# A change to a kernel

A Trainium2 kernel in raw Bass. Each change is traced through the code before it is run; then its result is given, and at the end why.

## The inputs

The reference program's inputs, by name, type and shape:

~~~text
x: float32 [8, 128, 512]
ctx_4096: float32 [8, 128, 512]
pos_BxS2: int32 [8, 128]
mask_BxSxS2_bk0: bool [8, 128, 128]
mask_Bx1x4096_ff1: float32 [8, 1, 512]
mask_BxSxS2_ik0: int32 [8, 128, 128]
L0_xattn_position_bias: float32 [32, 128, 128]
L0_xattn_ln_weight: float32 [512]
L0_xattn_w_q: float32 [4096, 512]
L0_xattn_w_k: float32 [4096, 512]
L0_xattn_w_v: float32 [4096, 512]
L0_xattn_w_out: float32 [512, 4096]
L0_ffn_W_base: float32 [512, 512]
L0_ffn_b_base: float32 [512]
L0_ffn_W_router: float32 [8, 512]
L0_ffn_b_router: float32 [8]
L0_ffn_lora_A: float32 [8, 512, 16]
L0_ffn_lora_B: float32 [8, 16, 512]
L1_xattn_Wq: float32 [64, 128]
L1_xattn_bq: float32 [64]
L1_xattn_Wk: float32 [64, 128]
L1_xattn_bk: float32 [64]
L1_xattn_Wv: float32 [64, 128]
L1_xattn_bv: float32 [64]
L1_xattn_Wo: float32 [128, 64]
L1_xattn_bo: float32 [128]
L1_ffn_weight: int8 [512, 512]
L1_ffn_weight_scales: float16 [512]
L1_ffn_bias: float16 [1, 512]
L2_xattn_Wq: float32 [512, 4096]
L2_xattn_Wk: float32 [512, 1024]
L2_xattn_Wv: float32 [512, 1024]
L2_xattn_Wo: float32 [4096, 512]
L2_ffn_w1: float32 [1376, 512]
L2_ffn_w2: float32 [1376, 512]
L2_ffn_w3: float32 [512, 1376]
L3_xattn_Wq: float32 [512, 4096]
L3_xattn_Wk: float32 [512, 1024]
L3_xattn_Wv: float32 [512, 1024]
L3_xattn_Wo: float32 [4096, 512]
L3_xattn_q_norm_w: float32 [128]
L3_xattn_k_norm_w: float32 [128]
L3_ffn_A_w: float32 [512, 512]
L3_ffn_B_w: float32 [512, 512]
L3_ffn_Wq_w: float32 [16, 512]
L3_ffn_keys: float32 [64, 16]
~~~

## The kernel

This version passes the check below. Parts that the changes do not touch are left out, as marked.

~~~python
import math
from contextlib import ExitStack
import numpy as np
import concourse.bass as bass
from concourse import mybir
F32 = mybir.dt.float32
F32R = mybir.dt.float32r
BF16 = mybir.dt.bfloat16
F16 = mybir.dt.float16
I32 = mybir.dt.int32
I8 = mybir.dt.int8
U8 = mybir.dt.uint8
ALU = mybir.AluOpType
ACT = mybir.ActivationFunctionType
AX = mybir.AxisListType
P = 128
NB = 8
D = 512
DC = D // P
NT = NB * P
BANK = 512
H = 32
HI, LO = 0, 1
PASSES = ((HI, HI), (HI, LO), (LO, HI))
NEG = -1.0e30
# ... lines 26 to 33 left out
class Steps:
    def __init__(self, engine, sem, base=0):
        self.engine, self.sem, self.base, self.n = engine, sem, base, 0
    def mark(self, ins):
        ins.then_inc(self.sem, 1)
        self.n += 1
    def wait(self):
        self.engine.wait_ge(self.sem, self.base + self.n)
class Stage:
    def __init__(self, nc, name):
        self.nc, self.name, self.ctx, self.sems = nc, name, ExitStack(), []
    def sem(self, name):
        s = self.nc.alloc_semaphore(name=f"{self.name}_{name}")
        self.sems.append(s)
        return s
    def sb(self, name, shape, dt=F32):
        return self.ctx.enter_context(self.nc.sbuf_tensor(f"{self.name}_{name}", shape, dt))
    def ps(self, name, shape, dt=F32):
        return self.ctx.enter_context(self.nc.psum_tensor(f"{self.name}_{name}", shape, dt))
# ... lines 53 to 56 left out
def mm3(nc, out, lhs, rhs, first=True, last=True):
    for i, (a, b) in enumerate(PASSES):
        ins = nc.tensor.matmul(out, lhs(a), rhs(b), start=first and i == 0, stop=last and i == 2)
    return ins
def load_stage(nc, x, ident, ctx_t, x_in, ident_in, ctxt_in):
    st = Stage(nc, "load")
    raw = st.sb("ctx_raw", [P, DC, NT])
    loaded, ctx_loaded = st.sem("loaded"), st.sem("ctx_loaded")
# ... lines 65 to 111 left out
def norm_stage(nc, name, x, ident, h_t, lnw_in=None):
    st = Stage(nc, name)
# ... lines 114 to 117 left out
    h_ready, tp_ready, hi_done, lo_done, own = (st.sem(n) for n in ("h_ready", "tp_ready", "hi_done", "lo_done", "own"))
# ... lines 119 to 127 left out
    src = h2 if rms else h
# ... lines 129 to 204 left out
        self.before = g * per + n if n or not isinstance(g, int) else g * per
        self.through = g * per + (n + 1)
        self.slot = n % 2
        self.turn = g * (per // 2) + (n // 2 + 1)
# ... lines 209 to 213 left out
        self.rope, self.qknorm, self.out_every, self.scale = rope, qknorm, out_every, scale
        self.groups = H // hpg
        self.kvh = hpg if own_kv else 1
        self.keys = kvb * P
# ... lines 218 to 237 left out
        for head in (0, 1):
# ... lines 239 to 276 left out
def attention_stage(nc, plan, x, ident, ctx_t, h_t, pieces_in, mask_in=None, bias_in=None, rope_sb=None, kq_norm_in=None):
    st = Stage(nc, plan.name)
    hpg, keys, kvh, kvb = plan.hpg, plan.keys, plan.kvh, plan.kvb
# ... lines 280 to 284 left out
    wo = st.sb("wo", [P, 2, 2, D], F32R)
# ... lines 286 to 296 left out
    top = st.sb("top", [P, 2, NB])
# ... lines 298 to 303 left out
        mask = words[:, :, :] if mask_in.shape[2] == P else words[:, :, :].bitcast(U8)
# ... lines 305 to 307 left out
        bias = st.sb("bias", [P, NB, P])
# ... lines 309 to 332 left out
    ptr = st.ps("ptr", [P, 2, BANK])
# ... lines 334 to 336 left out
     t_ready, t_hi, t_used, o_ready, o_hi, o_used, own, pool_set, pool_own) = (st.sem(n) for n in (
         "split_done", "a_ready", "a_hi", "a_used", "s_ready", "shift_ready", "exp_done",
         "inv_ready", "norm_done", "t_ready", "t_hi", "t_used", "o_ready", "o_hi", "o_used", "own",
         "pool_set", "pool_own"))
# ... lines 341 to 362 left out
    def body(engine, emit):
        with engine.Fori(0, NG - 1) as g:
            emit(g, False)
        emit(NG - 1, True)
    with nc.Block() as block:
# ... lines 368 to 546 left out
            def values(o):
                for key in plan.v_keys():
                    out = tile_of_a(o.a[key])
                    for i in range(plan.v_per):
                        n = key[1] * plan.v_per + i
                        b, src = n // kvb, (ctx_t, h_t)[n % kvb]
                        for c in range(DC):
                            ins = mm3(nc, out[:, i * plan.vcols:(i + 1) * plan.vcols],
                                      lambda p: src[:, p, c, b * P:(b + 1) * P],
                                      lambda p: wv[:, p, c, :, :], c == 0, c == DC - 1)
                    ins.then_inc(a_ready, 1)
# ... lines 558 to 567 left out
            def transpose(j, head, t):
                pe.wait_ge(norm_done, head * 2 + (t * 2 // NS + 1))
                flat = prob[:, j % 2, :, :].rearrange("p b k -> p (b k)")
                pe.wait_ge(t_used, head * NS + (t + 1))
                for i in range(4):
                    ins = nc.tensor.transpose(ptr[:, t % 2, i * P:(i + 1) * P],
                                              flat[:, t * BANK + i * P:t * BANK + (i + 1) * P], ident[:, :])
                ins.then_inc(t_ready, 1)
# ... lines 576 to 632 left out
                    def scores(tiles):
                        score_tiles((j + 1) % 2, kv_head, head + 1, tiles)
# ... lines 635 to 717 left out
            def keys_hi(o):
                for key in plan.k_keys():
                    dst = kt[:, key[1], HI, key[2] * BANK:(key[2] + 1) * BANK]
                    (rotated_hi if rope else hi)(o, key, dst)
# ... lines 722 to 731 left out
            def values_hi(o):
                for key in plan.v_keys():
                    blocks = slice(key[1] * plan.v_per, (key[1] + 1) * plan.v_per)
                    hi(o, key, v[:, HI, blocks, :].rearrange("p b n -> p (b n)"))
# ... lines 736 to 814 left out
        def _(dve):
            def lo(o, key, dst, hi_part, scale=None):
                dve.wait_ge(a_hi, o.hi[key].through)
                src = pa[:, o.a[key].slot, :]
# ... lines 819 to 823 left out
            def rotate(o, key):
                half = key[2]
                tile, cols = half + (2 if key[0] == "k" else 0), slice(half * BANK, (half + 1) * BANK)
                src = pa[:, o.a[key].slot, :]
# ... lines 828 to 850 left out
            def keys_lo(o):
                if rope:
                    for key in plan.k_keys():
                        rotate(o, key)
                for key in plan.k_keys():
                    cols = slice(key[2] * BANK, (key[2] + 1) * BANK)
                    (rotated_lo if rope else lo)(o, key, kt[:, key[1], LO, cols], kt[:, key[1], HI, cols])
            def joint_lo(o, key, steps):
# ... lines 859 to 865 left out
                src = pa[:, o.a[key].slot, :].rearrange("p (i w n) -> p i w n", i=2, w=2)
# ... lines 867 to 876 left out
            def values_lo(o):
                for key in plan.v_keys():
                    blocks = slice(key[1] * plan.v_per, (key[1] + 1) * plan.v_per)
                    lo(o, key, v[:, LO, blocks, :].rearrange("p b n -> p (b n)"),
                       v[:, HI, blocks, :].rearrange("p b n -> p (b n)"))
            def shifts(slot, head, tiles, steps):
# ... lines 883 to 893 left out
                for t in range(NS):
                    bs = slice(t * bps, (t + 1) * bps)
                    dve.wait_ge(s_ready, head * NS + (t + 1))
                    add = bias[:, bs, :] if biased else neg[:, bs, :]
# ... lines 898 to 1048 left out
def rope_stage(nc, cos, sin, pos_in, iota_in, tables_in):
    st = Stage(nc, "rope")
# ... lines 1051 to 1058 left out
    loaded, own, split_done, hot_ready, made, copied = (
        st.sem(n) for n in ("loaded", "own", "split_done", "hot_ready", "made", "copied"))
# ... lines 1061 to 1105 left out
def ffn0_stage(nc, x, ident, h_t, base_in, side_in, lora_b_in, b_base_in, b_router_in):
    st = Stage(nc, "f0")
# ... lines 1108 to 1133 left out
    with nc.Block() as block:
# ... lines 1135 to 1186 left out
        def _(dve):
# ... lines 1188 to 1220 left out
            steps.mark(nc.vector.reduce_sum(tau[:, :], sup[:, :, :], AX.X))
            steps.wait()
            steps.mark(nc.vector.scalar_tensor_tensor(tau[:, :], tau[:, :], -1.0, rcount[:, :], ALU.add, ALU.mult))
            steps.wait()
            steps.mark(nc.vector.tensor_tensor(z[:, :, :], z[:, :, :], tau[:, :, None].broadcast_to([P, NB, E0]), ALU.subtract))
# ... lines 1226 to 1230 left out
            gate = z[:, :, :].rearrange("p b e -> p (b e)")[:, :, None].broadcast_to([P, NB * E0, R0])
            nc.vector.tensor_tensor(lowr, lowr, gate, ALU.mult).then_inc(gate_ready, 1)
            dve.wait_ge(loaded, 48)
            for b in range(NB):
                steps.mark(nc.vector.tensor_tensor(x[:, b, :], x[:, b, :], b_base[:, :], ALU.add))
            for t in range(2):
                dve.wait_ge(tr_hi, t + 1)
                dst = gated[:, LO, 4 * t:4 * t + 4, :].rearrange("p b n -> p (b n)")
                hi = gated[:, HI, 4 * t:4 * t + 4, :].rearrange("p b n -> p (b n)")
                nc.vector.tensor_tensor(dst, p_tr[:, t, :], hi.bitcast(F32), ALU.subtract).then_inc(tr_lo, 1)
                steps.wait()
                for b in range(4 * t, 4 * t + 4):
                    dve.wait_ge(out_ready, b + 1)
                    nc.vector.tensor_tensor(x[:, b, :], p_out[:, b % 2, :], x[:, b, :], ALU.add).then_inc(out_used, 1)
            dve.wait_ge(out_used, NB)
    st.close()
DK = 64
PH = 8
DH = DK // PH
ROWS = 32
VC = 10
def norm_natural_stage(nc, name, x, h):
    st = Stage(nc, name)
    norm = Norm(st)
    own, done = st.sem("own"), st.sem("done")
    with nc.Block() as block:
        @block.gpsimd
        def _(pool):
            norm.set_half(nc)
            norm.rstd_on_gpsimd(nc, pool)
        @block.vector
        def _(dve):
            norm.stats_on_vector(nc, Steps(dve, own), x)
            dve.wait_ge(norm.rstd_ready, 1)
            for b in range(NB):
                norm.apply(nc, b, h[:, b, :], x).then_inc(done, 1)
            dve.wait_ge(done, NB)
    st.close()
def patch_attention_stage(nc, x, h, ident, ctx_in, mask_in, wqk_in, wv_in, wo_in, bqk_in, flag_in, bv_in, bo_in):
    st = Stage(nc, "a1")
    NP = D // P
    raw_w = st.sb("raw_w", [P, 4 * P + DK])
    w = st.sb("w", [P, 2, 4 * P + DK], F32R)
    raw_o = st.sb("raw_o", [DK, P])
    wo = st.sb("wo", [DK, 2, P], F32R)
    bqk = st.sb("bqk", [P, 4])
    flag = st.sb("flag", [P, 1])
    bv = st.sb("bv", [P, DK])
    bo = st.sb("bo", [P, 1])
    mask = st.sb("mask", [P, 2, D])
    keep = st.sb("keep", [P, D])
    gone = st.sb("gone", [P, D])
# ... lines 1283 to 1314 stand in the diff
            sp.dma_start(raw_w[:, 0:4 * P], wqk_in).then_inc(w_loaded, 16)
            sp.dma_start(raw_w[:, 4 * P:], wv_in).then_inc(w_loaded, 16)
            sp.dma_start(raw_o[:, :], wo_in).then_inc(w_loaded, 16)
            with nc.allow_non_contiguous_dma(reason="a few columns"):
                sp.dma_start(bqk[:, :], bqk_in).then_inc(w_loaded, 16)
# ... lines 1320 to 1409 stand in the diff
            steps.mark(nc.vector.tensor_copy(wo[:, HI, :], raw_o[:, :]))
            steps.mark(nc.vector.tensor_scalar(bqk[:, 0:2], bqk[:, 0:2], flag[:, 0:1], None, ALU.add))
# ... lines 1412 to 1509 stand in the diff
def ffn1_stage(nc, x, h, ident_bf, weight_in, scales_in, bias_in):
    st = Stage(nc, "f1")
    words = st.sb("words", [P, DC, D // 4], I32)
    w = st.sb("w", [P, DC, D], BF16)
    ws = st.sb("ws", [P, D], F16)
    bias = st.sb("bias", [P, D], F16)
    top = st.sb("top", [P, NB])
    scale = st.sb("scale", [P, NB])
    inv = st.sb("inv", [P, NB])
    step = st.sb("step", [P, 2, D])
    q = st.sb("q", [P, NB, D], BF16)
    qt = st.sb("qt", [P, 2, DC, P], BF16)
    y32 = st.sb("y32", [P, 2, D])
    y16 = st.sb("y16", [P, 2, D], F16)
    tp = st.ps("tp", [P, 2, 2 * BANK], BF16)
    acc = st.ps("acc", [P, 2, BANK])
    (loaded, w_ready, own, q_ready, tp_ready, qt_ready, acc_ready, y_ready, x_done) = (st.sem(n) for n in (
        "loaded", "w_ready", "own", "q_ready", "tp_ready", "qt_ready", "acc_ready", "y_ready", "x_done"))
    with nc.Block() as block:
        @block.sync
        def _(sp):
            sp.dma_start(words[:, :, :], weight_in.rearrange("(c p) n -> p c n", p=P)).then_inc(loaded, 16)
            sp.dma_start(ws[:, :], scales_in.rearrange("(o n) -> o n", o=1).broadcast_to([P, D])).then_inc(loaded, 16)
            sp.dma_start(bias[:, :], bias_in.broadcast_to([P, D])).then_inc(loaded, 16)
        @block.scalar
        def _(act):
            act.wait_ge(loaded, 48)
            nc.scalar.activation(w[:, :, :], words[:, :, :].bitcast(I8), ACT.Copy).then_inc(w_ready, 1)
            for b in range(NB):
# ... lines 1539 to 1541 left out
                nc.scalar.activation(qt[:, b % 2, :, :].rearrange("p c t -> p (c t)"), tp[:, b % 2, 0:D],
                                     ACT.Copy).then_inc(qt_ready, 1)
        @block.tensor
        def _(pe):
# ... lines 1546 to 1554 left out
            for b in range(NB):
# ... lines 1556 to 1558 left out
                if b >= 2:
                    pe.wait_ge(y_ready, b - 1)
# ... lines 1561 to 1564 left out
        def _(dve):
            steps = Steps(dve, own)
            for b in range(NB):
                steps.mark(nc.vector.tensor_reduce(top[:, b:b + 1], h[:, b, :], AX.X, ALU.max, apply_absolute_value=True))
            steps.wait()
            steps.mark(nc.vector.tensor_scalar(scale[:, :], top[:, :], 1.0 / 127.0, 1e-37, ALU.mult, ALU.max))
            steps.wait()
            steps.mark(nc.vector.reciprocal(inv[:, :], scale[:, :]))
# ... lines 1573 to 1579 left out
            dve.wait_ge(loaded, 48)
            for b in range(NB):
                dve.wait_ge(acc_ready, b + 1)
                nc.vector.tensor_tensor(y32[:, b % 2, :], acc[:, b % 2, :], ws[:, :], ALU.mult).then_inc(y_ready, 1)
                dve.wait_ge(y_ready, b + 1)
# ... lines 1585 to 1588 left out
                nc.vector.tensor_tensor(x[:, b, :], x[:, b, :], y16[:, b % 2, :], ALU.add).then_inc(x_done, 1)
            dve.wait_ge(x_done, NB)
    st.close()
NF4_PIECES = 3 * NH2 * D // (P * NF4_COLS)
def nf4_stage(nc, flat_in, rounded):
    st = Stage(nc, "nf4")
# ... lines 1595 to 1604 left out
    top = st.sb("top", [P, blocks])
# ... lines 1606 to 1612 left out
    loaded = [st.sem("loaded0"), st.sem("loaded1")]
    stored = [st.sem("stored0"), st.sem("stored1")]
    own, v_ready, t_ready, t_used, done, shifts_set = (
        st.sem(n) for n in ("own", "v_ready", "t_ready", "t_used", "done", "shifts_set"))
# ... lines 1617 to 1696 left out
def ffn2_stage(nc, x, ident, h_t, rounded):
    st = Stage(nc, "f2")
# ... lines 1699 to 1701 left out
    rows = st.sb("rows", [P, 2, 2, D])
# ... lines 1703 to 1708 left out
    ptr = st.ps("ptr", [P, 2, BANK])
    pg = st.ps("pg", [P, 2, BANK])
    pd = st.ps("pd", [P, 2, BANK])
    loaded = [st.sem("loaded0"), st.sem("loaded1")]
    (tr_ready, tr_hi, tr_used, g_ready, silu_done, a_done, g_used, a_hi, a_lo, d_ready, d_used, own) = (
        st.sem(n) for n in ("tr_ready", "tr_hi", "tr_used", "g_ready", "silu_done", "a_done", "g_used",
                            "a_hi", "a_lo", "d_ready", "d_used", "own"))
    turns = [(n, min(n * P, NH2 - P)) for n in range(HC2)]
    with nc.Block() as block:
# ... lines 1718 to 1730 left out
        def _(pe):
# ... lines 1732 to 1740 left out
            for n, start in turns:
                pe.wait_ge(loaded[n % 2], (n // 2 + 1) * 48)
                for which in range(3):
# ... lines 1744 to 1746 left out
                    for c in range(DC):
                        src = rows[:, n % 2, which, c * P:(c + 1) * P] if which < 2 else cols[:, n % 2, c, :]
# ... lines 1749 to 1829 left out
def ffn3_stage(nc, x, ident, h_t, a_in, b_in, router_in, keys_in):
    st = Stage(nc, "f3")
# ... lines 1832 to 1837 left out
    keys = st.sb("keys", [RD3, 2, E3], F32R)
# ... lines 1839 to 1851 left out
    ptr = st.ps("ptr", [P, 2, BANK])
    po = st.ps("po", [P, 2, BANK])
    (small_loaded, a_loaded, b_loaded, own, small_split, a_split, b_split, q_ready, q_hi, q_lo, s_ready, shift_ready,
     exp_done, z_ready, z_used, tr_ready, tr_hi, tr_used, o_ready, x_done) = (st.sem(n) for n in (
         "small_loaded", "a_loaded", "b_loaded", "own", "small_split", "a_split", "b_split", "q_ready", "q_hi", "q_lo",
         "s_ready", "shift_ready", "exp_done", "z_ready", "z_used", "tr_ready", "tr_hi", "tr_used", "o_ready", "x_done"))
# ... lines 1858 to 1994 left out
    st = Stage(nc, "store")
# ... lines 1996 to 2021 left out
    both = np.concatenate([freqs, freqs], axis=1)
# ... lines 2023 to 2025 left out
def program(nc, ins, out):
    rounded = nc.dram_tensor("nf4_rounded", (NF4_PIECES, P, NF4_COLS), F32, kind="Internal").ap()
    rounded_rows = rounded.rearrange("a p n -> (a p n)").rearrange("(r c) -> r c", c=D)
    with ExitStack() as ctx:
        def sb(name, shape, dt=F32):
            return ctx.enter_context(nc.sbuf_tensor(name, shape, dt))
        x = sb("x", [P, NB, D])
        ident = sb("ident", [P, P])
# ... lines 2034 to 2036 left out
        with nc.sbuf_tensor("h_t0", [P, 2, DC, NT], F32R) as h_t:
# ... lines 2038 to 2041 left out
        with nc.sbuf_tensor("h_nat", [P, NB, D], F32) as h:
# ... lines 2043 to 2046 left out
            with nc.sbuf_tensor("ident_bf", [P, P], BF16) as ident_bf:
# ... lines 2048 to 2056 left out
        with nc.sbuf_tensor("h_t1", [P, 2, DC, NT], F32R) as h_t:
            with nc.sbuf_tensor("cos", [P, NT], F32) as cos, nc.sbuf_tensor("sin", [P, NT], F32) as sin:
# ... lines 2059 to 2074 left out
    flag = np.zeros((4, ROWS), np.float32)
    flag[:, DH] = 1
    bqk = np.concatenate([spread(i["L1_xattn_bq"][:, None]), spread(i["L1_xattn_bk"][:, None])], 1)
# ... lines 2078 to 2102 left out
    arrays, ins = {}, {}
    for name, a in host_layout({k: np.asarray(v) for k, v in inputs.items()}).items():
        arrays[f"in_{name}"] = np.ascontiguousarray(a)
        ins[name] = nc.dram_tensor(f"in_{name}", a.shape, mybir.dt.from_np(a.dtype), kind="ExternalInput").ap()
# ... lines 2107 to 2109 left out
~~~

## The check

Each version is built for the chip and then run in the instruction-level simulator with its race detector on. The run must end, and the outputs must be finite and agree with the reference within bounds. A version can fail by a data race, a semaphore race, a deadlock, NaN or inf, wrong values, a read of memory that it has not written, or a refusal by the build. The simulator fills memory that was never written with NaN and refuses most reads of bytes that still belong to an earlier tile.

## Change 1, to the kernel above

~~~diff
--- before.py
+++ after.py
@@ -1283,32 +1283,50 @@
     hp = st.sb("hp", [P, 2, D], F32R)
     ctx = st.sb("ctx", [P, 2, D])
     cp = st.sb("cp", [P, 2, D], F32R)
-    q32 = st.sb("q32", [P, 4, D])
-    qp = st.sb("qp", [P, 2, 2, D], F32R)
-    kd = st.sb("kd", [P, 2, 2, NP, 4, P], F32R)
+    k32 = st.sb("k32", [P, 2, 2, D])
+    qp = st.sb("qp", [P, 2, 2, 2, D], F32R)
+    kd = st.sb("kd", [P, 2, 2, 2, 4, P], F32R)
     v32 = st.sb("v32", [P, NP, DK])
-    vp = st.sb("vp", [P, 2, NP, PH, VC], F32R)
+    vp = st.sb("vp", [P, 2, 2, NP, PH, VC], F32R)
     top = st.sb("top", [P, 2, PH])
     e = st.sb("e", [P, 2, PH, P])
     ep = st.sb("ep", [P, 2, 2, 4, P], F32R)
     rs = st.sb("rs", [P, PH])
     o32 = st.sb("o32", [P, 2, DK])
-    g32 = st.sb("g32", [DK, D])
-    gp = st.sb("gp", [DK, 2, D], F32R)
+    o_all = st.sb("o_all", [DK, NB, D])
+    gp = st.sb("gp", [DK, 2, 2, D], F32R)
     y = st.sb("y", [P, D])
     pj = st.ps("pj", [P, 2, BANK])
     psc = st.ps("psc", [P, 2, BANK])
     ptr = st.ps("ptr", [P, 2, BANK])
     pov = st.ps("pov", [P, BANK])
     pot = st.ps("pot", [P, BANK])
-    (w_loaded, w_split, own, split, pj_ready, pj_used, qkv_ready, sc_ready, sc_used, e_ready, exp_done, tr_ready,
-     tr_hi, tr_used, pv_ready, o_ready, ot_ready, g_ready, gs_ready, y_ready, x_done, ones_set, gone_ready, pool_own, o_seen) = (
-        st.sem(n) for n in (
-            "w_loaded", "w_split", "own", "split", "pj_ready", "pj_used", "qkv_ready", "sc_ready", "sc_used", "e_ready",
-            "exp_done", "tr_ready", "tr_hi", "tr_used", "pv_ready", "o_ready", "ot_ready", "g_ready", "gs_ready",
-            "y_ready", "x_done", "ones_set", "gone_ready", "pool_own", "o_seen"))
+    names = ("w_loaded w_split own split_hi split pj_ready pj_used q_hi k_ready kd_hi kd_lo v_ready vp_hi vp_ready "
+             "mask_ready sc_ready sc_used e_ready exp_done tr_ready tr_hi tr_used pv_ready o_ready o_seen ot_ready "
+             "ot_copied g_ready g_hi g_lo y_ready y_used x_done zeros_set pool_own kd_part mask_seen").split()
+    (w_loaded, w_split, own, split_hi, split, pj_ready, pj_used, q_hi, k_ready, kd_hi, kd_lo, v_ready, vp_hi, vp_ready,
+     mask_ready, sc_ready, sc_used, e_ready, exp_done, tr_ready, tr_hi, tr_used, pv_ready, o_ready, o_seen, ot_ready,
+     ot_copied, g_ready, g_hi, g_lo, y_ready, y_used, x_done, zeros_set, pool_own, kd_part, mask_seen) = (st.sem(n) for n in names)
     loaded = [st.sem("loaded0"), st.sem("loaded1")]
+    mask_again = [st.sem("mask_again0"), st.sem("mask_again1")]
     INV = 1.0 / math.sqrt(DH)
+    PJ = 5
+    LAST = NB * NP - 1
+    def wait(engine, sem, value):
+        if not (isinstance(value, int) and value <= 0):
+            engine.wait_ge(sem, value)
+    def body(engine, patch):
+        with engine.Fori(0, NB // 2 - 1) as g:
+            for slot in range(2):
+                for s in range(NP):
+                    patch(g * 2 + slot, slot, s, True, True)
+        for slot in range(2):
+            for s in range(NP):
+                patch(NB - 2 + slot, slot, s, slot == 0, False)
+    def rows(i):
+        return slice(ROWS * i, ROWS * (i + 1))
+    def slots(slot, s, ahead):
+        return (slot + (s + ahead) // NP) % 2, (s + ahead) % NP
     with nc.Block() as block:
         @block.sync
         def _(sp):
@@ -1320,90 +1338,219 @@
                 sp.dma_start(flag[:, :], flag_in).then_inc(w_loaded, 16)
                 sp.dma_start(bo[:, :], bo_in.rearrange("(p o) -> p o", o=1)).then_inc(w_loaded, 16)
             sp.dma_start(bv[:, :], bv_in.rearrange("(o n) -> o n", o=1).broadcast_to([P, DK])).then_inc(w_loaded, 16)
+            def load_mask(b, slot, sem):
+                sp.dma_start(mask[:, slot, :], mask_in[bass.ds(b, 1), :].broadcast_to([P, D])).then_inc(sem, 16)
             def load(b, slot):
-                sp.dma_start(mask[:, slot, :], mask_in[bass.ds(b, 1), :].broadcast_to([P, D])).then_inc(loaded[slot], 16)
+                load_mask(b, slot, loaded[slot])
                 sp.dma_start(ctx[:, slot, :], ctx_in[bass.ds(b, 1), :, :].rearrange("o p n -> p (o n)")
                              ).then_inc(loaded[slot], 16)
             load(0, 0)
             load(1, 1)
             with sp.Fori(0, NB // 2 - 1) as g:
                 for slot in range(2):
-                    sp.wait_ge(x_done, g * 2 + (slot + 1))
+                    sp.wait_ge(split, g * 4 + (2 * slot + 2))
+                    sp.wait_ge(mask_ready, g * 2 + (slot + 1))
                     load(g * 2 + (slot + 2), slot)
+            for b in range(NB):
+                sp.wait_ge(mask_ready, NB)
+                if b >= 2:
+                    sp.wait_ge(y_used, b - 1)
+                load_mask(b, b % 2, mask_again[b % 2])
         @block.gpsimd
         def _(pool):
-            nc.gpsimd.memset(kd[:, :, :, :, :, :].bitcast(F32), 0.0).then_inc(ones_set, 1)
-            nc.gpsimd.memset(vp[:, HI, :, :, DH:VC].bitcast(F32), 1.0).then_inc(ones_set, 1)
-            nc.gpsimd.memset(vp[:, LO, :, :, DH:VC].bitcast(F32), 0.0).then_inc(ones_set, 1)
+            nc.gpsimd.memset(kd[:, :, :, :, :, :].bitcast(F32), 0.0).then_inc(zeros_set, 1)
+            nc.gpsimd.memset(vp[:, :, HI, :, :, DH:VC].bitcast(F32), 1.0).then_inc(zeros_set, 1)
+            nc.gpsimd.memset(vp[:, :, LO, :, :, DH:VC].bitcast(F32), 0.0).then_inc(zeros_set, 1)
+            def masks(b, slot, turn):
+                pool.wait_ge(loaded[slot], turn * 32)
+                wait(pool, k_ready, b)
+                pool.sem_inc(mask_seen, 1)
+                steps = Steps(pool, pool_own, b * 2)
+                steps.mark(nc.gpsimd.tensor_scalar(keep[:, :], mask[:, slot, :], 0.0, 1.0, ALU.is_gt, ALU.mult))
+                steps.wait()
+                steps.mark(nc.gpsimd.tensor_scalar(gone[:, :], keep[:, :], 0.0, NEG, ALU.is_equal, ALU.mult))
+                steps.wait()
+                nc.gpsimd.tensor_tensor(gone[:, :], gone[:, :], flag[:, 0:1].broadcast_to([P, D]),
+                                        ALU.mult).then_inc(mask_ready, 1)
+            def keys_lo(n, pslot, bslot, s):
+                pool.wait_ge(kd_hi, n + 1)
+                for i in range(4):
+                    nc.gpsimd.tensor_tensor(
+                        kd[rows(i), pslot, LO, :, i, :], k32[rows(i), bslot, :, s * P:(s + 1) * P],
+                        kd[rows(i), pslot, HI, :, i, :].bitcast(F32), ALU.subtract).then_inc(kd_part, 1)
+                    pool.wait_ge(kd_part, n * 4 + (i + 1))
+                pool.sem_inc(kd_lo, 1)
+            def values_lo(b, slot):
+                pool.wait_ge(vp_hi, b + 1)
+                nc.gpsimd.tensor_tensor(
+                    vp[:, slot, LO, :, :, 0:DH].rearrange("p s h d -> p (s h) d"),
+                    v32[:, :, :].rearrange("p s (h d) -> p (s h) d", d=DH),
+                    vp[:, slot, HI, :, :, 0:DH].rearrange("p s h d -> p (s h) d").bitcast(F32),
+                    ALU.subtract).then_inc(vp_ready, 1)
+            pool.wait_ge(w_loaded, 7 * 16)
+            masks(0, 0, 1)
+            keys_lo(0, 0, 0, 0)
+            keys_lo(1, 1, 0, 1)
+            values_lo(0, 0)
+            masks(1, 1, 1)
+            def patch(b, slot, s, has1):
+                if has1 or s + 2 < NP:
+                    bslot, ahead = slots(slot, s, 2)
+                    keys_lo(b * NP + (s + 2), s % 2, bslot, ahead)
+                if s == 2 and has1:
+                    values_lo(b + 1, 1 - slot)
+            with pool.Fori(0, NB // 2 - 1) as g:
+                for slot in range(2):
+                    for s in range(NP):
+                        patch(g * 2 + slot, slot, s, True)
+                    masks(g * 2 + (slot + 2), slot, g + 2)
+            for slot in range(2):
+                for s in range(NP):
+                    patch(NB - 2 + slot, slot, s, slot == 0)
         @block.tensor
         def _(pe):
+            def project(b, slot, tiles):
+                for i in tiles:
+                    if i == 0:
+                        pe.wait_ge(split, b * 2 + 2)
+                    wait(pe, pj_used, b * PJ + (i - 1 if i else 0))
+                    if i < 4:
+                        t = (i + 2) % 4
+                        mm3(nc, pj[:, i % 2, :], lambda p: w[:, p, t * P:(t + 1) * P], lambda p: hp[:, p, :]
+                            ).then_inc(pj_ready, 1)
+                        continue
+                    for s in range(NP):
+                        ins = mm3(nc, pj[:, 0, s * DK:(s + 1) * DK], lambda p: cp[:, p, s * P:(s + 1) * P],
+                                  lambda p: w[:, p, 4 * P:])
+                    ins.then_inc(pj_ready, 1)
+            def scores(n, pslot, bslot, s):
+                pe.wait_ge(kd_lo, n + 1)
+                for t in range(2):
+                    wait(pe, sc_used, n * 2 + (t - 1))
+                    mm3(nc, psc[:, t, :], lambda p: qp[:, bslot, p, t, s * P:(s + 1) * P],
+                        lambda p: kd[:, pslot, p, t, :, :].rearrange("p i j -> p (i j)")).then_inc(sc_ready, 1)
+            def patch(b, slot, s, has1, has2):
+                n = b * NP + s
+                if has1 or s + 1 < NP:
+                    bslot, ahead = slots(slot, s, 1)
+                    if ahead == 0:
+                        pe.wait_ge(pj_used, b * PJ + (PJ + 4))
+                    scores(n + 1, (s + 1) % 2, bslot, ahead)
+                pe.wait_ge(exp_done, n + 1)
+                for t in range(2):
+                    pe.wait_ge(tr_used, n * 2 + (t + 1))
+                    for i in range(4):
+                        ins = nc.tensor.transpose(ptr[:, t, i * P:(i + 1) * P], e[:, s % 2, 4 * t + i, :], ident[:, :])
+                    ins.then_inc(tr_ready, 1)
+                if has1 and s < 3:
+                    project(b + 1, 1 - slot, ((0, 1), (2, 3), (4,))[s])
+                if s == 0:
+                    pe.wait_ge(vp_ready, b + 1)
+                pe.wait_ge(o_ready, n + 1)
+                for t in range(2):
+                    pe.wait_ge(tr_used, n * 2 + (t + 3))
+                    for i in range(4):
+                        head = 4 * t + i
+                        ins = mm3(nc, pov[:, head * VC:(head + 1) * VC], lambda p: ep[:, p, t, i, :],
+                                  lambda p: vp[:, slot, p, s, head, :])
+                ins.then_inc(pv_ready, 1)
+                if s == 0:
+                    pe.wait_ge(ot_copied, b + 1)
+                pe.wait_ge(o_ready, n + 2)
+                pe.sem_inc(o_seen, 1)
+                ins = nc.tensor.transpose(pot[0:DK, s * P:(s + 1) * P], o32[:, s % 2, :], ident[:, :])
+                if s == NP - 1:
+                    ins.then_inc(ot_ready, 1)
             pe.wait_ge(w_split, 2)
-            pe.wait_ge(ones_set, 3)
-            with pe.Fori(0, NB) as b:
-                pe.wait_ge(split, b * 2 + 2)
-                for t in range(4):
-                    if t >= 2:
-                        pe.wait_ge(pj_used, b * 6 + (t - 1))
-                    mm3(nc, pj[:, t % 2, :], lambda p: w[:, p, t * P:(t + 1) * P], lambda p: hp[:, p, :]).then_inc(pj_ready, 1)
-                pe.wait_ge(pj_used, b * 6 + 3)
-                for s in range(NP):
-                    ins = mm3(nc, pj[:, 0, s * DK:(s + 1) * DK], lambda p: cp[:, p, s * P:(s + 1) * P],
-                              lambda p: w[:, p, 4 * P:])
-                ins.then_inc(pj_ready, 1)
-                pe.wait_ge(qkv_ready, b * 1 + 1)
-                def scores(s):
-                    for t in range(2):
-                        if s > 0:
-                            pe.wait_ge(sc_used, b * (2 * NP) + (2 * s + t - 1))
-                        ins = mm3(nc, psc[:, t, :], lambda p: qp[:, p, t, s * P:(s + 1) * P],
-                                  lambda p: kd[:, p, t, s, :, :].rearrange("p i j -> p (i j)"))
-                        ins.then_inc(sc_ready, 1)
-                scores(0)
-                for s in range(NP):
-                    if s + 1 < NP:
-                        scores(s + 1)
-                    pe.wait_ge(exp_done, b * NP + (s + 1))
-                    for t in range(2):
-                        pe.wait_ge(tr_used, b * (2 * NP) + (2 * s + t + 1))
-                        for i in range(4):
-                            ins = nc.tensor.transpose(ptr[:, t, i * P:(i + 1) * P], e[:, s % 2, 4 * t + i, :], ident[:, :])
-                        ins.then_inc(tr_ready, 1)
-                    if s > 0:
-                        pe.wait_ge(o_ready, b * NP + s)
-                    for t in range(2):
-                        pe.wait_ge(tr_used, b * (2 * NP) + (2 * s + t + 3))
-                        for i in range(4):
-                            head = 4 * t + i
-                            ins = mm3(nc, pov[:, head * VC:(head + 1) * VC], lambda p: ep[:, p, t, i, :],
-                                      lambda p: vp[:, p, s, head, :])
-                    ins.then_inc(pv_ready, 1)
-                    pe.wait_ge(o_ready, b * NP + (s + 1))
-                    pe.sem_inc(o_seen, 1)
-                    ins = nc.tensor.transpose(pot[0:DK, s * P:(s + 1) * P], o32[:, s % 2, :], ident[:, :])
-                    if s == NP - 1:
-                        ins.then_inc(ot_ready, 1)
-                pe.wait_ge(gs_ready, b + 1)
-                mm3(nc, pj[:, 1, :], lambda p: wo[:, p, :], lambda p: gp[:, p, :]).then_inc(pj_ready, 1)
-                pe.wait_ge(x_done, b + 1)
+            pe.wait_ge(zeros_set, 3)
+            project(0, 0, range(PJ))
+            pe.wait_ge(pj_used, 4)
+            scores(0, 0, 0, 0)
+            body(pe, patch)
+            for b in range(NB):
+                pe.wait_ge(g_lo, b + 1)
+                if b >= 2:
+                    pe.wait_ge(y_used, b - 1)
+                mm3(nc, pj[:, b % 2, :], lambda p: wo[:, p, :], lambda p: gp[:, b % 2, p, :]).then_inc(y_ready, 1)
         @block.scalar
         def _(act):
-            with act.Fori(0, NB) as b:
-                for t in range(4):
-                    act.wait_ge(pj_ready, b * 6 + (t + 1))
-                    nc.scalar.activation(q32[:, t, :], pj[:, t % 2, :], ACT.Identity, bias=bqk[:, t:t + 1]).then_inc(pj_used, 1)
+            def split_his(b, slot):
+                wait(act, pj_ready, b * PJ)
+                nc.scalar.activation(hp[:, HI, :], h[:, bass.ds(b, 1), :].rearrange("p o n -> p (o n)"),
+                                     ACT.Copy).then_inc(split_hi, 1)
+                nc.scalar.activation(cp[:, HI, :], ctx[:, slot, :], ACT.Copy).then_inc(split_hi, 1)
+            def queries_hi(b, slot):
+                for t in range(2):
+                    act.wait_ge(pj_ready, b * PJ + (t + 3))
+                    nc.scalar.activation(qp[:, slot, HI, t, :], pj[:, t, :], ACT.Identity, bias=bqk[:, t:t + 1]).then_inc(q_hi, 1)
+            def keys_hi(n, pslot, bslot, s, b):
+                act.wait_ge(k_ready, b + 1)
+                wait(act, sc_ready, n * 2 - 2)
+                for i in range(4):
+                    ins = nc.scalar.activation(kd[rows(i), pslot, HI, :, i, :], k32[rows(i), bslot, :, s * P:(s + 1) * P],
+                                               ACT.Copy)
+                ins.then_inc(kd_hi, 1)
+            def values_hi(b, slot):
+                act.wait_ge(v_ready, b + 1)
+                nc.scalar.activation(vp[:, slot, HI, :, :, 0:DH].rearrange("p s h d -> p (s h) d"),
+                                     v32[:, :, :].rearrange("p s (h d) -> p (s h) d", d=DH), ACT.Copy).then_inc(vp_hi, 1)
+            def exp(n, pslot):
+                act.wait_ge(e_ready, n + 1)
+                sl = e[:, pslot, :, :].rearrange("p h j -> p (h j)")
+                nc.scalar.activation(sl, sl, ACT.Exp, scale=INV).then_inc(exp_done, 1)
+            def patch(b, slot, s, has1, has2):
+                n = b * NP + s
+                for t in range(2):
+                    act.wait_ge(tr_ready, n * 2 + (t + 1))
+                    nc.scalar.activation(ep[:, HI, t, :, :].rearrange("p i j -> p (i j)"), ptr[:, t, :], ACT.Copy).then_inc(tr_hi, 1)
+                if has1 or s + 1 < NP:
+                    exp(n + 1, (s + 1) % 2)
+                if has1 or s + 2 < NP:
+                    bslot, ahead = slots(slot, s, 2)
+                    keys_hi(n + 2, s % 2, bslot, ahead, b + (s + 2) // NP)
+                if has1 and s == 1:
+                    queries_hi(b + 1, 1 - slot)
+                if has1 and s == 2:
+                    values_hi(b + 1, 1 - slot)
+                if s == 3:
+                    if has2:
+                        act.wait_ge(loaded[slot], load_turn[0] * 32)
+                        split_his(b + 2, slot)
+                    act.wait_ge(ot_ready, b + 1)
+                    nc.scalar.activation(o_all[:, bass.ds(b, 1), :].rearrange("p o n -> p (o n)"), pot[0:DK, :],
+                                         ACT.Copy).then_inc(ot_copied, 1)
+            load_turn = [1]
+            act.wait_ge(zeros_set, 3)
+            act.wait_ge(loaded[0], 32)
+            split_his(0, 0)
+            act.wait_ge(w_split, 2)
+            keys_hi(0, 0, 0, 0, 0)
+            keys_hi(1, 1, 0, 1, 0)
+            queries_hi(0, 0)
+            values_hi(0, 0)
+            exp(0, 0)
+            act.wait_ge(loaded[1], 32)
+            split_his(1, 1)
+            with act.Fori(0, NB // 2 - 1) as g:
+                load_turn[0] = g + 2
+                for slot in range(2):
+                    for s in range(NP):
+                        patch(g * 2 + slot, slot, s, True, True)
+            for slot in range(2):
                 for s in range(NP):
-                    act.wait_ge(e_ready, b * NP + (s + 1))
-                    sl = e[:, s % 2, :, :].rearrange("p h j -> p (h j)")
-                    nc.scalar.activation(sl, sl, ACT.Exp, scale=INV).then_inc(exp_done, 1)
-                    for t in range(2):
-                        act.wait_ge(tr_ready, b * (2 * NP) + (2 * s + t + 1))
-                        nc.scalar.activation(ep[:, HI, t, :, :].rearrange("p i j -> p (i j)"), ptr[:, t, :],
-                                             ACT.Copy).then_inc(tr_hi, 1)
-                act.wait_ge(ot_ready, b + 1)
-                nc.scalar.activation(g32[:, :], pot[0:DK, :], ACT.Gelu).then_inc(g_ready, 1)
+                    patch(NB - 2 + slot, slot, s, slot == 0, False)
+            act.wait_ge(ot_copied, NB + 1)
+            for b in range(NB):
+                nc.scalar.activation(o_all[:, b, :], o_all[:, b, :], ACT.Gelu).then_inc(g_ready, 1)
+                if b >= 2:
+                    act.wait_ge(y_ready, b - 1)
+                act.wait_ge(g_ready, b + 1)
+                nc.scalar.activation(gp[:, b % 2, HI, :], o_all[:, b, :], ACT.Copy).then_inc(g_hi, 1)
         @block.vector
         def _(dve):
             dve.sem_inc(tr_used, 2)
+            dve.sem_inc(o_ready, 1)
+            dve.sem_inc(ot_copied, 1)
             steps = Steps(dve, own)
             dve.wait_ge(w_loaded, 7 * 16)
             steps.mark(nc.vector.tensor_copy(w[:, HI, :], raw_w[:, :]))
@@ -1412,98 +1559,92 @@
             steps.wait()
             nc.vector.tensor_tensor(w[:, LO, :], raw_w[:, :], w[:, HI, :].bitcast(F32), ALU.subtract).then_inc(w_split, 1)
             nc.vector.tensor_tensor(wo[:, LO, :], raw_o[:, :], wo[:, HI, :].bitcast(F32), ALU.subtract).then_inc(w_split, 1)
+            def split_los(b, slot):
+                for i, (dst, src) in enumerate(((hp, h[:, bass.ds(b, 1), :].rearrange("p o n -> p (o n)")), (cp, ctx[:, slot, :]))):
+                    dve.wait_ge(split_hi, b * 2 + (i + 1))
+                    nc.vector.tensor_tensor(dst[:, LO, :], src, dst[:, HI, :].bitcast(F32), ALU.subtract).then_inc(split, 1)
+            def keys(b, slot, steps):
+                dve.wait_ge(mask_ready, b + 1)
+                wait(dve, kd_lo, b * NP - NP)
+                for t in range(2):
+                    dve.wait_ge(pj_ready, b * PJ + (t + 1))
+                    ins = nc.vector.scalar_tensor_tensor(k32[:, slot, t, :], pj[:, t, :], bqk[:, 2 + t:3 + t], keep[:, :],
+                                                         ALU.add, ALU.mult)
+                    ins.then_inc(pj_used, 1)
+                dve.wait_ge(pj_used, b * PJ + 2)
+                nc.vector.tensor_tensor(k32[:, slot, :, :], k32[:, slot, :, :], gone[:, None, :].broadcast_to([P, 2, D]),
+                                        ALU.add).then_inc(k_ready, 1)
+            def queries_lo(b, slot):
+                for t in range(2):
+                    dve.wait_ge(q_hi, b * 2 + (t + 1))
+                    nc.vector.scalar_tensor_tensor(qp[:, slot, LO, t, :], pj[:, t, :], bqk[:, t:t + 1],
+                                                   qp[:, slot, HI, t, :].bitcast(F32), ALU.add, ALU.subtract).then_inc(pj_used, 1)
+            def values(b):
+                dve.wait_ge(pj_ready, b * PJ + 5)
+                wait(dve, vp_ready, b)
+                vt = pj[:, 0, 0:NP * DK].rearrange("p (s n) -> p s n", n=DK)
+                nc.vector.tensor_tensor(v32[:, :, :], vt, bv[:, None, :].broadcast_to([P, NP, DK]), ALU.add).then_inc(v_ready, 1)
+                dve.wait_ge(v_ready, b + 1)
+                dve.sem_inc(pj_used, 1)
+            def shifted(n, pslot, steps):
+                for t in range(2):
+                    dve.wait_ge(sc_ready, n * 2 + (t + 1))
+                    ins = nc.vector.reduce_max(top[:, pslot, 4 * t:4 * t + 4],
+                                               psc[:, t, :].rearrange("p (i j) -> p i j", j=P), AX.X)
+                steps.mark(ins)
+                steps.wait()
+                for t in range(2):
+                    nc.vector.tensor_tensor(e[:, pslot, 4 * t:4 * t + 4, :],
+                                            psc[:, t, :].rearrange("p (i j) -> p i j", j=P),
+                                            top[:, pslot, 4 * t:4 * t + 4, None].broadcast_to([P, 4, P]),
+                                            ALU.subtract).then_inc(sc_used, 1)
+                dve.wait_ge(sc_used, n * 2 + 2)
+                dve.sem_inc(e_ready, 1)
+            split_los(0, 0)
+            keys(0, 0, steps)
+            queries_lo(0, 0)
+            values(0)
+            shifted(0, 0, steps)
+            split_los(1, 1)
             first = steps.n
-            PER = 24 + 2 * NP
-            dve.wait_ge(ones_set, 3)
-            def batch(b, slot, turn):
-                steps = Steps(dve, own, b * PER + first)
-                dve.wait_ge(loaded[slot], turn * 32)
-                steps.mark(nc.vector.tensor_copy(hp[:, HI, :], h[:, bass.ds(b, 1), :].rearrange("p o n -> p (o n)")))
-                steps.mark(nc.vector.tensor_copy(cp[:, HI, :], ctx[:, slot, :]))
-                steps.mark(nc.vector.tensor_scalar(keep[:, :], mask[:, slot, :], 0.0, None, ALU.is_gt))
+            PER = 2 * NP
+            def patch(b, slot, s, has1, has2):
+                n = b * NP + s
+                steps = Steps(dve, own, b * PER + (first + 2 * s))
+                if has1 or s + 1 < NP:
+                    shifted(n + 1, (s + 1) % 2, steps)
+                for t in range(2):
+                    dve.wait_ge(tr_hi, n * 2 + (t + 1))
+                    nc.vector.tensor_tensor(ep[:, LO, t, :, :].rearrange("p i j -> p (i j)"), ptr[:, t, :],
+                                            ep[:, HI, t, :, :].rearrange("p i j -> p (i j)").bitcast(F32),
+                                            ALU.subtract).then_inc(tr_used, 1)
+                if has1 and s == 0:
+                    keys(b + 1, 1 - slot, steps)
+                if has1 and s == 1:
+                    queries_lo(b + 1, 1 - slot)
+                if has1 and s == 2:
+                    values(b + 1)
+                dve.wait_ge(pv_ready, n + 1)
+                ov = pov[:, 0:PH * VC].rearrange("p (h c) -> p h c", c=VC)
+                steps.mark(nc.vector.reciprocal(rs[:, :], ov[:, :, DH]))
                 steps.wait()
-                nc.vector.tensor_tensor(hp[:, LO, :], h[:, bass.ds(b, 1), :].rearrange("p o n -> p (o n)"),
-                                        hp[:, HI, :].bitcast(F32), ALU.subtract).then_inc(split, 1)
-                nc.vector.tensor_tensor(cp[:, LO, :], ctx[:, slot, :], cp[:, HI, :].bitcast(F32), ALU.subtract).then_inc(split, 1)
-                steps.mark(nc.vector.tensor_scalar(gone[:, :], keep[:, :], 0.0, NEG, ALU.is_equal, ALU.mult))
-                steps.wait()
-                steps.mark(nc.vector.tensor_scalar(gone[:, :], gone[:, :], flag[:, 0:1], None, ALU.mult))
-                dve.wait_ge(pj_used, b * 6 + 4)
-                for t in (2, 3):
-                    steps.mark(nc.vector.tensor_tensor(q32[:, t, :], q32[:, t, :], keep[:, :], ALU.mult))
-                steps.wait()
-                for t in (2, 3):
-                    steps.mark(nc.vector.tensor_tensor(q32[:, t, :], q32[:, t, :], gone[:, :], ALU.add))
-                steps.wait()
-                steps.mark(nc.vector.tensor_copy(qp[:, HI, :, :], q32[:, 0:2, :]))
-                for i in range(4):
-                    rows = slice(ROWS * i, ROWS * (i + 1))
-                    steps.mark(nc.vector.tensor_copy(kd[rows, HI, :, :, i, :].rearrange("p t s j -> p (t s) j"),
-                                                     q32[rows, 2:4, :].rearrange("p t (s j) -> p (t s) j", j=P)))
-                dve.wait_ge(pj_ready, b * 6 + 5)
-                vt = pj[:, 0, 0:NP * DK].rearrange("p (s n) -> p s n", n=DK)
-                steps.mark(nc.vector.tensor_tensor(v32[:, :, :], vt, bv[:, None, :].broadcast_to([P, NP, DK]), ALU.add))
-                steps.wait()
-                dve.sem_inc(pj_used, 1)
-                v32h = v32[:, :, :].rearrange("p s (h d) -> p (s h) d", d=DH)
-                steps.mark(nc.vector.tensor_copy(vp[:, HI, :, :, 0:DH].rearrange("p s h d -> p (s h) d"), v32h))
-                steps.mark(nc.vector.tensor_tensor(qp[:, LO, :, :], q32[:, 0:2, :], qp[:, HI, :, :].bitcast(F32), ALU.subtract))
-                for i in range(4):
-                    rows = slice(ROWS * i, ROWS * (i + 1))
-                    steps.mark(nc.vector.tensor_tensor(
-                        kd[rows, LO, :, :, i, :].rearrange("p t s j -> p (t s) j"),
-                        q32[rows, 2:4, :].rearrange("p t (s j) -> p (t s) j", j=P),
-                        kd[rows, HI, :, :, i, :].rearrange("p t s j -> p (t s) j").bitcast(F32), ALU.subtract))
-                steps.wait()
-                steps.mark(nc.vector.tensor_tensor(
-                    vp[:, LO, :, :, 0:DH].rearrange("p s h d -> p (s h) d"), v32h,
-                    vp[:, HI, :, :, 0:DH].rearrange("p s h d -> p (s h) d").bitcast(F32), ALU.subtract))
-                steps.wait()
-                dve.sem_inc(qkv_ready, 1)
-                def shifted(s):
-                    for t in range(2):
-                        dve.wait_ge(sc_ready, b * (2 * NP) + (2 * s + t + 1))
-                        ins = nc.vector.reduce_max(top[:, s % 2, 4 * t:4 * t + 4],
-                                                   psc[:, t, :].rearrange("p (i j) -> p i j", j=P), AX.X)
-                    steps.mark(ins)
-                    steps.wait()
-                    for t in range(2):
-                        ins = nc.vector.tensor_tensor(e[:, s % 2, 4 * t:4 * t + 4, :],
-                                                      psc[:, t, :].rearrange("p (i j) -> p i j", j=P),
-                                                      top[:, s % 2, 4 * t:4 * t + 4, None].broadcast_to([P, 4, P]),
-                                                      ALU.subtract)
-                        ins.then_inc(sc_used, 1)
-                    dve.wait_ge(sc_used, b * (2 * NP) + (2 * s + 2))
-                    dve.sem_inc(e_ready, 1)
-                shifted(0)
-                for s in range(NP):
-                    if s + 1 < NP:
-                        shifted(s + 1)
-                    for t in range(2):
-                        dve.wait_ge(tr_hi, b * (2 * NP) + (2 * s + t + 1))
-                        nc.vector.tensor_tensor(ep[:, LO, t, :, :].rearrange("p i j -> p (i j)"), ptr[:, t, :],
-                                                ep[:, HI, t, :, :].rearrange("p i j -> p (i j)").bitcast(F32),
-                                                ALU.subtract).then_inc(tr_used, 1)
-                    dve.wait_ge(pv_ready, b * NP + (s + 1))
-                    ov = pov[:, 0:PH * VC].rearrange("p (h c) -> p h c", c=VC)
-                    steps.mark(nc.vector.reciprocal(rs[:, :], ov[:, :, DH]))
-                    steps.wait()
-                    nc.vector.tensor_tensor(o32[:, s % 2, :].rearrange("p (h d) -> p h d", d=DH), ov[:, :, 0:DH],
-                                            rs[:, :, None].broadcast_to([P, PH, DH]), ALU.mult).then_inc(o_ready, 1)
-                dve.wait_ge(g_ready, b + 1)
-                steps.mark(nc.vector.tensor_copy(gp[:, HI, :], g32[:, :]))
-                steps.wait()
-                nc.vector.tensor_tensor(gp[:, LO, :], g32[:, :], gp[:, HI, :].bitcast(F32), ALU.subtract).then_inc(gs_ready, 1)
-                dve.wait_ge(pj_ready, b * 6 + 6)
-                steps.mark(nc.vector.scalar_tensor_tensor(y[:, :], pj[:, 1, :], bo[:, 0:1], mask[:, slot, :], ALU.add, ALU.mult))
-                steps.wait()
-                dve.sem_inc(pj_used, 1)
-                xb = x[:, bass.ds(b, 1), :].rearrange("p o n -> p (o n)")
-                nc.vector.tensor_tensor(xb, xb, y[:, :], ALU.add).then_inc(x_done, 1)
-                assert steps.n == PER, steps.n
-            with dve.Fori(0, NB // 2) as g:
-                for slot in range(2):
-                    batch(g * 2 + slot, slot, g + 1)
+                nc.vector.tensor_tensor(o32[:, s % 2, :].rearrange("p (h d) -> p h d", d=DH), ov[:, :, 0:DH],
+                                        rs[:, :, None].broadcast_to([P, PH, DH]), ALU.mult).then_inc(o_ready, 1)
+                if has2 and s == 3:
+                    split_los(b + 2, slot)
+            body(dve, patch)
+            for b in range(NB):
+                dve.wait_ge(g_hi, b + 1)
+                nc.vector.tensor_tensor(gp[:, b % 2, LO, :], o_all[:, b, :], gp[:, b % 2, HI, :].bitcast(F32),
+                                        ALU.subtract).then_inc(g_lo, 1)
+                dve.wait_ge(y_ready, b + 1)
+                dve.wait_ge(mask_again[b % 2], (b // 2 + 1) * 16)
+                if b > 0:
+                    dve.wait_ge(x_done, b)
+                nc.vector.scalar_tensor_tensor(y[:, :], pj[:, b % 2, :], bo[:, 0:1], mask[:, b % 2, :],
+                                               ALU.add, ALU.mult).then_inc(y_used, 1)
+                dve.wait_ge(y_used, b + 1)
+                nc.vector.tensor_tensor(x[:, b, :], x[:, b, :], y[:, :], ALU.add).then_inc(x_done, 1)
             dve.wait_ge(x_done, NB)
     st.close()
 ROUND = 1.5 * 2.0 ** 23
~~~

### Trace

1. Diff in order.
   - Buffers: `q32` and `g32` go. `k32`, `o_all` and second slots for `qp`, `vp`, `gp` arrive, and `kd` becomes two patch slots. 37 semaphore names plus `mask_again`. Helpers `wait`, `body`, `rows`, `slots`.
   - sp: mask and context loads gated by `split` and `mask_ready`, then mask reloads.
   - Pool: memsets, masks, `kd` LO, `vp` LO.
   - PE: projections of batch b+1 spread over batch b's patches, output projections at the end.
   - ACT: HI parts, exp, `pot` copy, late Gelu.
   - DVE: LO parts, keys, values, softmax, final residual.

2. Names and space. The string holds 14 names up to `vp_ready`, 12 from `mask_ready` to `ot_ready`, and 11 from `ot_copied` to `mask_seen`, which is 37; the unpack lists the same 37 in the same order. The larger tiles per partition are `qp` 16 KiB, `kd` 16, `o_all` 16, `k32` 8, `e` 8, `ep` 8, `gp` 8 and `vp` 5. With `x` and `h_nat` at 16 each and `ctx_t` at 32, the total stays near 182 KiB of the 208 usable. PSUM is unchanged: 2+2+2+1+1 = 8 banks.

3. Trip counts. `engine.Fori(0, NB // 2 - 1)` gives g = 0..2, batches 0 to 5, and the tail does 6 and 7. At b=5 `has2` splits batch 7; in the tail `has1` is true for 6 only. Pool masks in the loop cover 2..7, with 0 and 1 in the prelude; sp loads 2..7. These agree.

4. Are the projection banks overwritten early? Each batch adds 2 + 2 + 1 = 5 to `pj_used`. Tile i waits `b * PJ + (i - 1 if i else 0)`: i=2 wants 5b+1 (keys t=0 has read bank 0), i=3 wants 5b+2, i=4 wants 5b+3 (query t=0 read from bank 0). Tiles 0 and 1 want 5b, all of the previous batch. ACT's query read precedes DVE's through `q_hi`. Closed.

5. `kd` slots. `keys_hi(n)` waits `sc_ready` at 2n-2, which is both tiles of scores n-2, the last reader of that slot. Pool then waits `kd_hi` at n+1, and PE waits `kd_lo` at n+1. The four ACT writes signal only through the last; the Trainium skill's PSUM page calls ScalarE's queue strict FIFO, and the signal sits on the last producing instruction. Pool waits `kd_part` after every part, so the Q7 non-barrier warning in the skill's GPSIMD page is met. The zero off-diagonal blocks come from the memset; ACT waits `zeros_set` 3, and Pool's own LO write follows through `kd_hi`.

6. `k32` slot reuse. Keys b waits `kd_lo` at 4b-4. For b=2 that is 4, so patches 0..3 of batch 0 are finished, ACT's reads included. For b=1 the integer 0 is skipped or met. `keep` and `gone`: `masks(b)` waits `k_ready` at b, so keys b-1 has finished; its `keep` readers were awaited by `pj_used` before the add. Closed.

7. Scores. `sc_used` at 2n-1 and 2n frees the two banks from patch n-1. `qp`: batch b+1 is written at s=1 into the slot last read by batch b-1; ACT's `pj_ready` wait is on a later matmul than those scores, and the skill states that matmuls complete in program order. The first reader of the new batch waits `pj_used` at 5(b+1)+4, past both query LO writes.

8. `hp`/`cp` are single. `split_his(b+2)` waits `pj_ready` at 5(b+2), all five projections of b+1, the last issued by PE at s=2 of batch b. Prelude: batch 1 waits 5, also right. sp reloads `ctx` after `split` 4g+2slot+2 and `mask` after `mask_ready` 2g+slot+1; each follows the corresponding wait on `loaded`, so the next DMA increments cannot mix with them.

9. Values. DVE writes `v32` for b after `vp_ready` reaches b. ACT writes `vp[1-slot]` at s=2 of batch b; PV of batch b-1 lies before transposes whose `tr_ready` ACT has already awaited. PE waits `vp_ready` b+1 at s=0. The ones and zeros columns are set for both slots and only `0:DH` is rewritten.

10. Softmax loop. With the initial two, `tr_used` 2n+t+1 frees `ptr[t]` and 2n+t+3 means `ep` is complete. With the initial one, `o_ready` n+1 frees `pov` and n+2 means `o32` is ready. Is `ot_copied`, raised by two engines, ambiguous? ACT's first increment needs `ot_ready` 1, after PE's wait for 1, which only DVE can meet; 2 then needs both. Closed. Own marks: two per patch, `PER` 8; patch 31 lacks the first, but its base is fixed and its wait is base+1.

11. Deadlock, prelude. PE tile 2 needs a DVE key read, which needs `mask_ready` 1; Pool's `masks(0, 0, 1)` comes first. Pool's `keys_lo` needs ACT, which needs `k_ready` 1. DVE's `shifted(0...)` needs `kd_lo` 1; ACT's `exp(0, 0)` follows values; then `split_his(1, 1)` meets DVE's `split_los(1, 1)`, placed after `shifted`. No cycle.

12. Deadlock, middle: b=2, s=0, n=8. PE issues scores 9 (`kd_lo` 10, made at Pool patch 7), transposes, then tiles 0 and 1 of batch 3 before waiting on PV inputs; DVE runs keys before `pv_ready`. At s=2, Pool's `keys_lo(12)` needs `k_ready` 4, given at s=0. At s=3, scores 12 need `pj_used` 19, given at s=1. `masks(4)` at the batch end needs `k_ready` 4. No cycle.

13. Ending. Gelu runs after `ot_copied` 9. `gp[b%2]` is reused after `y_ready` b-1, `pj[b%2]` after `y_used` b-1, `mask` after `y_used` b-1 and `mask_ready` 8; `mask_again` is awaited at 16(b//2+1) with one reload outstanding per slot. `y` is rewritten after `x_done` b. The arithmetic stays (pj+bo)*mask.

14. Operands. Pool touches SBUF only. The key, query and final DVE operations take one PSUM tensor each. The two SBUF inputs of each Pool part start at the same partition 32i. Key arithmetic is still (k+bias)*keep+gone.

15. Forecast: no fault stands. The riskiest access is ACT overwriting a `kd` slot, closed by `wait(act, sc_ready, n * 2 - 2)`. What remains is builder acceptance of Pool writes to F32R tiles. A pass is expected.

Verdict before the run: it passes the check (chance of passing: 83 in 100).

### Result

The version passed the check.

## Why change 1 passed

A near version failed with a data race:

~~~text
RaceCondition: Serialization hazard (Pool instruction with Q7 core 0 reading SBUF partitions 32-47 then Pool instruction with Q7 core 2 reading SBUF partitions 32-47): the earlier instruction is Pool instruction #407 and engine Pool is only synchronized with Pool instructions through #401 when the current instruction issues; two Q7 cores both reading, or both writing, the same 16 SBUF partitions at the same time can corrupt data and hang the Pool engine (seen on trn2 hardware). Make the Pool engine wait for the earlier instruction's completion before it issues the current one.
Earlier instruction:
[cut]
~~~

From that version to this one:

~~~diff
--- before.py
+++ after.py
@@ -1304,8 +1304,8 @@
     names = ("w_loaded w_split own split_hi split pj_ready pj_used q_hi k_ready kd_hi kd_lo v_ready vp_hi vp_ready "
              "mask_ready sc_ready sc_used e_ready exp_done tr_ready tr_hi tr_used pv_ready o_ready o_seen ot_ready "
-             "ot_copied g_ready g_hi g_lo y_ready y_used x_done zeros_set pool_own").split()
+             "ot_copied g_ready g_hi g_lo y_ready y_used x_done zeros_set pool_own kd_part mask_seen").split()
     (w_loaded, w_split, own, split_hi, split, pj_ready, pj_used, q_hi, k_ready, kd_hi, kd_lo, v_ready, vp_hi, vp_ready,
      mask_ready, sc_ready, sc_used, e_ready, exp_done, tr_ready, tr_hi, tr_used, pv_ready, o_ready, o_seen, ot_ready,
-     ot_copied, g_ready, g_hi, g_lo, y_ready, y_used, x_done, zeros_set, pool_own) = (st.sem(n) for n in names)
+     ot_copied, g_ready, g_hi, g_lo, y_ready, y_used, x_done, zeros_set, pool_own, kd_part, mask_seen) = (st.sem(n) for n in names)
     loaded = [st.sem("loaded0"), st.sem("loaded1")]
     mask_again = [st.sem("mask_again0"), st.sem("mask_again1")]
@@ -1365,4 +1365,5 @@
                 pool.wait_ge(loaded[slot], turn * 32)
                 wait(pool, k_ready, b)
+                pool.sem_inc(mask_seen, 1)
                 steps = Steps(pool, pool_own, b * 2)
                 steps.mark(nc.gpsimd.tensor_scalar(keep[:, :], mask[:, slot, :], 0.0, 1.0, ALU.is_gt, ALU.mult))
@@ -1375,8 +1376,9 @@
                 pool.wait_ge(kd_hi, n + 1)
                 for i in range(4):
-                    ins = nc.gpsimd.tensor_tensor(
+                    nc.gpsimd.tensor_tensor(
                         kd[rows(i), pslot, LO, :, i, :], k32[rows(i), bslot, :, s * P:(s + 1) * P],
-                        kd[rows(i), pslot, HI, :, i, :].bitcast(F32), ALU.subtract)
-                ins.then_inc(kd_lo, 1)
+                        kd[rows(i), pslot, HI, :, i, :].bitcast(F32), ALU.subtract).then_inc(kd_part, 1)
+                    pool.wait_ge(kd_part, n * 4 + (i + 1))
+                pool.sem_inc(kd_lo, 1)
             def values_lo(b, slot):
                 pool.wait_ge(vp_hi, b + 1)
~~~

The place most likely to break is `keys_lo`. Its four Pool operations start at partitions 0, 32, 64 and 96, while `values_lo` and `masks` start at 0 across all 128.

The message gives the deciding rule: Q7 cores count from the operand's start. Core 0 of the `rows(1)` part therefore reads 32-47, and core 2 of a full-width operation reads the same partitions. Two cores there at once can corrupt data or hang the engine.

The near version marked only the last part, with `ins.then_inc(kd_lo, 1)`, and Pool never waited on it. The following `pool.wait_ge(vp_hi, b + 1)` does not cover those parts. Its message fits a part starting at 32 (#407) followed by a full-width operation. The pair is not named; `keys_lo(1, 1, 0, 1)` then `values_lo(0, 0)` is likely.

Here each part increments `kd_part`, and Pool waits `n * 4 + (i + 1)` before issuing more. The reverse order is covered too: after `masks(1, 1, 1)`, part 0 uses the same core map, and its completion, joined over all eight cores (the Trainium skill's GPSIMD reference), precedes part 1.

On a chip. No chip run of this version is shown, and a pass in the simulator leaves that open.

The trace in hindsight. The forecast was right. Step 5 decided it: "Pool waits `kd_part` after every part" names the protecting line. Its reason was only part of the cause: it cites the warning about stale reads across cores, whereas the near version's hazard was two cores both reading partitions 32-47. The trace never set part starts of 32 against the full-width `values_lo` and `masks`, and step 15 put the main risk at the `sc_ready` wait instead. The pass settles step 15's doubt, a guess, about builder acceptance of Pool writes to F32R tiles. No second fault was named.

To carry over. When Pool compute is split into instructions with different start partitions, map the Q7 cores from each start and check that Pool waits for completion before an instruction with another map touches the same 16 partitions, in both orders.
